# A change to a kernel

A Trainium2 kernel in raw Bass. Each change is traced through the code before it is run; then its result is given, and at the end why.

## The inputs

From the reference program:

~~~python
kernel_name = 'mk_seq_preln_d1_jaxref_r8_2e1bd5'
_drawn_inputs = setup_inputs
def setup_inputs(seed: int=0):
    np.random.seed(seed)
    _w = jnp.asarray
    def _L0_attn_setup():
        import math
        import jax, jax.numpy as jnp
        import numpy as np
        H = 16
        EPS = 1e-06
        def _rmsnorm(x, w):
            xf = x.astype(jnp.float32)
            y = xf * jax.lax.rsqrt(jnp.mean(xf * xf, axis=-1, keepdims=True) + EPS)
            return (y * w).astype(x.dtype)
        key = jax.random.key(seed)
        ks = jax.random.split(key, 4)
        B, S, D = (4, 192, 256)
        return {'x': jax.random.normal(ks[0], (B, S, D), jnp.float32), 'w_qkv': jax.random.normal(ks[1], (D, 3 * D), jnp.float32) * (1.0 / math.sqrt(D)), 'b_qkv': jnp.zeros((3 * D,), jnp.float32), 'q_ln_w': jnp.ones((D,), jnp.float32), 'k_ln_w': jnp.ones((D,), jnp.float32), 'w_out': jax.random.normal(ks[2], (D, D), jnp.float32) * (1.0 / math.sqrt(D)), 'b_out': jnp.zeros((D,), jnp.float32)}
    _L0_attn_in = _L0_attn_setup()
    def _L0_ffn_setup():
        import jax, jax.numpy as jnp
        import numpy as np
        HIDDEN = 256
        INTER = 688
        LUT_SIZE = 16
        def _ghost_linear(x, idx, lut):
            w = lut[idx]
            return jnp.einsum('bsh,oh->bso', x, w)
        key = jax.random.key(seed)
        k_x, k_lut, k_g, k_u, k_d = jax.random.split(key, 5)
        x = jax.random.normal(k_x, (2, 512, HIDDEN), dtype=jnp.float32)
        lut = jax.random.normal(k_lut, (LUT_SIZE,), dtype=jnp.float32) * 0.02
        gate_idx = jax.random.randint(k_g, (INTER, HIDDEN), 0, LUT_SIZE, dtype=jnp.int32)
        up_idx = jax.random.randint(k_u, (INTER, HIDDEN), 0, LUT_SIZE, dtype=jnp.int32)
        down_idx = jax.random.randint(k_d, (HIDDEN, INTER), 0, LUT_SIZE, dtype=jnp.int32)
        return {'x': x, 'lut': lut, 'gate_idx': gate_idx, 'up_idx': up_idx, 'down_idx': down_idx}
    _L0_ffn_in = _L0_ffn_setup()
    _d = {'L0_attn_x': _L0_attn_in['x'], 'L0_attn_w_qkv': _L0_attn_in['w_qkv'], 'L0_attn_b_qkv': _L0_attn_in['b_qkv'], 'L0_attn_q_ln_w': _L0_attn_in['q_ln_w'], 'L0_attn_k_ln_w': _L0_attn_in['k_ln_w'], 'L0_attn_w_out': _L0_attn_in['w_out'], 'L0_attn_b_out': _L0_attn_in['b_out'], 'L0_ffn_lut': _L0_ffn_in['lut'], 'L0_ffn_gate_idx': _L0_ffn_in['gate_idx'], 'L0_ffn_up_idx': _L0_ffn_in['up_idx'], 'L0_ffn_down_idx': _L0_ffn_in['down_idx']}
    _x0 = _d['L0_attn_x']
    _d['L0_attn_x'] = jax.random.normal(jax.random.fold_in(jax.random.key(seed), 1), (4, 1024, 256), dtype=_x0.dtype)
    del _x0
    return _d
def setup_inputs(seed=0):
    import zlib
    import numpy as np
    out = dict(_drawn_inputs(seed))
    spreads = {'L0_attn_b_qkv': (0.0, 0.1),
     'L0_attn_q_ln_w': (1.0, 0.6),
     'L0_attn_k_ln_w': (1.0, 0.587),
     'L0_attn_b_out': (0.0, 0.1)}
    factors = {}
    for name, (base, spread) in spreads.items():
        noise = np.random.default_rng([zlib.crc32(name.encode()), seed]).standard_normal(out[name].shape)
        drawn = base * np.exp(spread * noise) if base else spread * noise
        out[name] = jnp.asarray(drawn.astype(out[name].dtype))
    for name, factor in factors.items():
        out[name] = (out[name] * factor).astype(out[name].dtype)
    return out
~~~

## The kernel

This version passes the check below. Parts that the changes do not touch are left out, as marked.

~~~python
import struct
from contextlib import ExitStack
import concourse.bass as bass
from concourse import mybir
F32 = mybir.dt.float32
F32R = mybir.dt.float32r
BF16 = mybir.dt.bfloat16
I32 = mybir.dt.int32
ALU = mybir.AluOpType
ACT = mybir.ActivationFunctionType
AX_X = mybir.AxisListType.X
P = 128
BANK = 512
# ... lines 14 to 16 left out
class Tally:
    def __init__(self, eng):
        self.eng, self.seen = eng, {}
    def __call__(self, sem, by=1):
        name = sem.name
        self.seen[name] = (sem, self.seen.get(name, (sem, 0))[1] + by)
        return self.seen[name][1]
    def count(self, sem):
        return self.seen.get(sem.name, (sem, 0))[1]
    def settle(self):
        self.eng.drain()
        for sem, n in self.seen.values():
            self.eng.sem_inc(sem, -n)
        self.seen = {}
def layer_kernel(nc, x, w_qkv, b_qkv, q_ln_w, k_ln_w, w_out, b_out, lut, gate_idx, up_idx, down_idx, out):
    B, S, D = x.shape
    H = 16
    HD = D // H
    INTER = gate_idx.shape[0]
    NLUT = lut.shape[0]
    KD = D // P
    RT = S // P
    GH = 4
    NG = H // GH
    QC = 256
    NQC = S // QC
# ... lines 43 to 45 left out
    KROWS = NTERM * HD
    SROWS = KROWS + 3
    OC = (INTER + P - 1) // P
    OCP = OC * P
    LAST = INTER - (OC - 1) * P
    WCOLS = 2 * KD * OCP + OC * D
    UP0, DOWN0 = KD * OCP, 2 * KD * OCP
    NCH = WCOLS // BANK
    LUTB = NCH // (B - 1)
# ... lines 55 to 60 stand in the diff
    CHUNK_END = {UNITS.index((qc, 2 * qc + 1)): qc for qc in range(NQC)}
    def is_diag(l):
        qc, kt = UNITS[l]
        return kt >= 2 * qc
# ... lines 65 to 79 left out
    FILL_LEAD = 6
# ... lines 81 to 98 left out
    def place_jobs(carry, nxt):
        jobs = {u: [] for u in range(NG * NU)}
        if carry:
            for u, job in zip([0, 2, 5, 6], TAIL, strict=True):
                jobs[u].append(job + ("before",))
        for g in range(NG):
            for l, qc in CHUNK_END.items():
                u = NU * g + l + (4 if qc == NQC - 2 else 3)
                if u < NG * NU:
                    jobs[u].append(("C", g, qc))
            if g < NG - 1 or nxt:
                jobs[NU * g + CUT_UNIT + 1].append(("N", (g + 1) % NG))
        if nxt:
            free = [u for u in range(STATS_UNITS[-1] + 2, 3 * NU - FILL_LEAD - 7) if not jobs[u]]
            for u, step in zip(free, STEPS, strict=False):
                jobs[u] += step
            assert len(free) >= len(STEPS)
        for t, u in zip(range(EARLY_V, RT), [1, 3, 6, 8, 14, 15], strict=True):
            jobs[u].append(("V", t))
        g0 = (NG - 1) * NU
        for u, job in [(5, ("OT", 0)), (6, ("OP", 0)), (7, ("OP", 1)), (9, ("OT", 1)), (10, ("OP", 2)),
                       (11, ("OP", 3)), (16, ("OT", 2)), (17, ("OP", 4)), (18, ("OP", 5))]:
            jobs[g0 + u].append(job)
# ... lines 122 to 134 stand in the diff
                  for carry, nxt in ((False, True), (True, True), (True, False))}
    with ExitStack() as ctx:
        def sb(name, shape, dt=F32):
            return ctx.enter_context(nc.sbuf_tensor(name, shape, dt))
        def sem(name):
            return ctx.enter_context(nc.semaphore(name))
        ident = sb("ident", [P, P])
        identb = sb("identb", [P, P], BF16)
        causal = sb("causal", [P, BANK], BF16)
        wqkv = sb("wqkv", [P, KD, 3 * D])
        wout = sb("wout", [P, KD, D])
# ... lines 146 to 151 left out
        xnT = sb("xnT", [P, KD, S])
        stats = sb("stats", [P, RT, 6])
# ... lines 154 to 170 left out
        attn = sb("attn", [P, RT, D])
# ... lines 172 to 175 left out
        wlook = sb("wlook", [P, WCOLS])
# ... lines 177 to 188 left out
        whi = sb("whi", [P, WCOLS], F32R)
        wlo = sb("wlo", [P, WCOLS], F32R)
        xTh = sb("xTh", [P, 2, KD, CH], F32R)
        xTl = sb("xTl", [P, 2, KD, CH], F32R)
# ... lines 193 to 195 left out
        x2_dram = nc.dram_tensor("x2_scratch", (B * S, D), F32, kind="Internal").ap()
        sc = ctx.enter_context(nc.psum_tensor("sc", [P, 2, GH, QC], F32))
        mx = ctx.enter_context(nc.psum_tensor("mx", [P, 2, BANK], F32))
        ov = ctx.enter_context(nc.psum_tensor("ov", [P, BANK], F32))
        ms = ctx.enter_context(nc.psum_tensor("ms", [P, BANK], F32))
# ... lines 201 to 203 left out
        class Banks:
            def __init__(self):
                self.turn, self.turns = 0, None
            def of(self, *use):
                if self.turns is None:
                    k = self.turn % len(PROLOGUE)
                    self.turn += 1
                    return k, PROLOGUE[k]
                k = self.turns[use]
                return k, RING[k]
# ... lines 214 to 218 left out
        xin_used = sem("xin_used")
        xn_ready, xn_free = sem("xn_ready"), sem("xn_free")
        bank_free = [sem(f"bank_free{i}") for i in range(4)]
        misc_act, misc_dve = sem("misc_act"), sem("misc_dve")
        var_ready, rstd_ready = sem("var_ready"), sem("rstd_ready")
# ... lines 224 to 235 left out
        x2_ready = sem("x2_ready")
        x2_stored = [sem("x2_stored0"), sem("x2_stored1")]
        picked_ready, picked_free, lut_done = sem("picked_ready"), sem("picked_free"), sem("lut_done")
# ... lines 239 to 246 stand in the diff
        f_y_ready, f_y_free, f_out_ready = sem("f_y_ready"), sem("f_y_free"), sem("f_out_ready")
        f_stored = [sem("f_stored0"), sem("f_stored1")]
        x_rows = x.rearrange("b (t p) d -> b p t d", p=P)
        x_flat = x.rearrange("b s d -> (b s) d")
        out_flat = out.rearrange("b s d -> (b s) d")
        x2f = xin[:, :, :].rearrange("p (c t) d -> p c t d", c=2)
# ... lines 253 to 259 stand in the diff
        idx_gub = probs[:, :, :, :].rearrange("p a h q -> p (a h q)").bitcast(BF16)[:, 0:2 * OC * D].rearrange("p (g c d) -> p g c d", g=2, c=OC)
        idx_downb = attn[:, :, :].rearrange("p t d -> p (t d)").bitcast(BF16)[:, 0:KD * INTER].rearrange("p (h n) -> p h n", h=KD)
        IDX_BANKS = []
        for i in range(2):
            for k in range(KD):
                IDX_BANKS.append((P, (i * KD + k) * OCP, INTER,
                                  [idx_gub[0:min(P, INTER - c * P), i, c, k * P:(k + 1) * P] for c in range(OC)]))
        for c0, c1 in ((0, 4), (4, OC - 1), (OC - 1, OC)):
            rows = min(P, INTER - c0 * P)
            IDX_BANKS.append((rows, DOWN0 + c0 * D, (c1 - c0) * D,
                              [idx_downb[:, h, c * P:c * P + rows] for c in range(c0, c1) for h in range(KD)]))
        bias_row = attn[0:3, 0:4, :].rearrange("p a d -> p (a d)")
        bias_rest = attn[0:3, 4:8, :].rearrange("p a d -> p (a d)")
        bias_cut = parts[0:3, :, 0, :]
        GB = [scf[:, 0:BANK], scf[:, BANK:2 * BANK]]
        UB = [scf[:, 2 * BANK:3 * BANK], scf[:, 3 * BANK:4 * BANK]]
        YB = [mx[:, 0, :], mx[:, 1, :]]
        TB = [ov[:, :], ms[:, :]]
        block = ctx.enter_context(nc.Block())
        @block.sync
        def _(sp):
            n = Tally(sp)
            sp.dma_start(bias_row[:, 0:3 * D], b_qkv.partition_broadcast(3)).then_inc(bias_in, 16)
            sp.dma_start(bias_row[:, 3 * D:], b_out.partition_broadcast(3)).then_inc(bias_in, 16)
            sp.dma_start(xin[:, :, :], x_rows[0]).then_inc(x_in, 16)
            sp.dma_start(wqkv[:, :, :], w_qkv.rearrange("(k p) n -> p k n", p=P)).then_inc(weights_in, 16)
            sp.wait_ge(bias_cut_ready, 1)
            for i in range(3):
                sp.dma_start(bias[i:i + 1, :], bias_cut[i:i + 1, i, :]).then_inc(bias_placed, 16)
            sp.dma_start(lnw[:, 0:D], q_ln_w.partition_broadcast(P)).then_inc(consts_in, 16)
            sp.dma_start(lnw[:, D:], k_ln_w.partition_broadcast(P)).then_inc(consts_in, 16)
            sp.dma_start(wout[:, :, :], w_out.rearrange("(k p) n -> p k n", p=P)).then_inc(weights_in, 16)
            sp.dma_start(lut_sb[:, :], lut.partition_broadcast(P)).then_inc(consts_in, 16)
            def parts_out(quarters):
                for i in quarters:
                    sp.wait_ge(parts_ready, n(parts_ready))
                    cols = slice(i * S // 4, (i + 1) * S // 4)
                    sp.dma_start(parts_dram[:, :, :, cols].rearrange("i a p s -> p i a s"),
                                 parts[:, :, :, cols]).then_inc(parts_stored, 16)
                if 3 in quarters:
                    sp.wait_ge(parts_stored, n(parts_stored, 4 * 16))
            def stack(g):
                p0 = (g % 2) * (GH * HD)
                for dst, half, terms in ((qs[g], g // 2, Q_PART), (ks[g], 2 + g // 2, K_PART)):
                    for j, part in enumerate(terms):
                        sp.dma_start(dst[HD * j:HD * (j + 1), :, :],
                                     parts_dram[part, half, p0:p0 + GH * HD, :].rearrange("(h d) s -> d h s", h=GH)
                                     ).then_inc(stack_ready[g], 16)
            def shift(g):
                sp.wait_ge(mcutT_ready, n(mcutT_ready))
                for i in range(3):
                    sp.dma_start(qs[g][KROWS + i:KROWS + i + 1, :, :].rearrange("p h (t n) -> p (h t) n", n=P),
                                 mcutT[32 * i:32 * (i + 1), :]).then_inc(shift_ready, 16)
            def x2_out(r0, t):
                sp.wait_ge(x2_ready, n(x2_ready))
                sp.dma_start(x2_dram[bass.ds(r0 + t * P, P), :], x2t[:, t % 2, :]).then_inc(x2_stored[t % 2], 16)
            sp.sem_inc(stack_free, 1)
            parts_out(range(4))
            for g in range(NG - 1):
                stack(g)
            shift(0)
            def body(b, carry, nxt):
# ... lines 322 to 327 stand in the diff
                    for t in (RT - 2, RT - 1):
                        x2_out((b - 1) * S, t)
                shift(1)
# ... lines 331 to 333 left out
                if nxt:
                    sp.wait_ge(stack_free, n(stack_free))
# ... lines 336 to 338 left out
                if nxt:
                    sp.wait_ge(stack_free, n(stack_free))
                    stack(1)
                    sp.wait_ge(stack_free, n(stack_free))
                    stack(2)
                else:
                    sp.wait_ge(stack_free, n(stack_free, NG - 1))
                r0 = b * S
                for t in range(2):
                    sp.dma_start(xres[:, t, :], x_flat[bass.ds(r0 + t * P, P), :]).then_inc(xres_in[t], 16)
                for t in range(RT - 2 if nxt else RT):
# ... lines 350 to 352 left out
                    if t + 2 < RT:
                        sp.dma_start(xres[:, t % 2, :],
                                     x_flat[bass.ds(r0 + (t + 2) * P, P), :]).then_inc(xres_in[t % 2], 16)
                n.settle()
            n.settle()
            body(0, False, True)
# ... lines 359 to 369 stand in the diff
                    for t in range(TC):
                        sp.wait_ge(f_out_ready, n(f_out_ready))
                        sp.dma_start(out_flat[bass.ds(r0 + t * P, P), :], yt[:, t % 2, :]).then_inc(f_stored[t % 2], 16)
                    if more:
                        sp.wait_ge(f_x2_used, n(f_x2_used))
                        sp.dma_start(x2f[:, c], x2_dram[bass.ds(r0 + 2 * CH, CH), :].rearrange("(t p) d -> p t d", p=P)
                                     ).then_inc(f_x2_in[c], 16)
                n.settle()
            with sp.Fori(0, NCHUNK // 2 - 1) as i:
# ... lines 379 to 381 left out
        def _(pool):
            n = Tally(pool)
            nc.gpsimd.memset(ident[:, :], 0.0).then_inc(pool_self, 1)
# ... lines 385 to 395 left out
            pool.drain().then_inc(made, 1)
            def last_part(t):
                pool.wait_ge(p2_ready, n(p2_ready))
                r = rest[:, t % 2, :].rearrange("p (a r) -> p a r", a=4)
                cols = slice(t * P, (t + 1) * P)
                nc.gpsimd.tensor_tensor(parts[:, 2, :, cols], r, parts[:, 1, :, cols],
                                        ALU.subtract).then_inc(rest_free, 1)
                if t % 2 == 1:
                    pool.drain().then_inc(parts_ready, 1)
            def roots_of_rows(m):
                pool.wait_ge(var_ready, n(var_ready))
                nc.gpsimd.tensor_tensor(rstd[:, 0:m], var[:, 0:m], minus_half[:, 0:m], ALU.pow).then_inc(rstd_ready, 1)
# ... lines 408 to 413 left out
            pool.sem_inc(pool_self, -3)
# ... lines 415 to 426 left out
            n.settle()
            def body(b, carry, nxt):
                jobs = place_jobs(carry, nxt)
                step = 0
                for u in range(NG * NU):
# ... lines 432 to 437 left out
                    for job in jobs.get(u - 2, []):
                        if job[0] == "T":
                            last_part(job[1])
                    for job in jobs.get(u - 1, []):
                        if job[0] == "K":
# ... lines 443 to 448 stand in the diff
                        w = wlook[:, bass.ds((b * LUTB + i) * BANK, BANK)]
                        nc.gpsimd.tensor_tensor(w, w, picked[:, step % 2, :], ALU.add).then_inc(picked_free, 1)
                        step += 1
                n.settle()
# ... lines 453 to 462 stand in the diff
                n.settle()
            roots_of_rows(TC)
        @block.scalar
        def _(act):
            n = Tally(act)
            def x_part(t):
                act.wait_ge(misc_act, n(misc_act))
                k, m = banks.of("X", t)
                nc.scalar.copy(xnT[:, :, t * P:(t + 1) * P],
                               m[:, 0:D].rearrange("p (k r) -> p k r", k=KD)).then_inc(bank_free[k], 1)
            def v_part(t):
                act.wait_ge(misc_act, n(misc_act))
                k, m = banks.of("V", t)
                nc.scalar.copy(vaug[:, t, :, 0:HD],
                               m[:, 0:D].rearrange("p (h c) -> p h c", h=H)).then_inc(bank_free[k], 1)
            def qk_part(i, t):
                act.wait_ge(misc_act, n(misc_act))
                k, m = banks.of("QK"[i], t)
                nc.scalar.copy(qkraw[:, t % 2, i * D:(i + 1) * D], m[:, 0:D])
                last = nc.scalar.activation(sqj[:, i, :], m[:, 0:D], ACT.Square, accum_out=ss[:, t % 2, i:i + 1])
                if i == 0:
                    last.then_inc(bank_free[k], 1)
                else:
                    last.then_inc(ss_ready, 1)
                    act.drain().then_inc(bank_free[k], 1)
            def t_part(t):
                act.wait_ge(misc_act, n(misc_act))
# ... lines 490 to 496 left out
            banks = Banks()
            full = (OC - 1) * P
            for i, src in enumerate((gate_idx, up_idx)):
                act.dma_start(idx_gu[:, i, 0:OC - 1, :], src[0:full, :].rearrange("(c p) d -> p c d", p=P)).then_inc(idx_in, 16)
                act.dma_start(idx_gu[0:LAST, i, OC - 1, :], src[full:, :]).then_inc(idx_in, 16)
# ... lines 502 to 516 left out
            for i in range(2):
                nc.scalar.copy(idx_gub[:, i, 0:OC - 1, :], idx_gu[:, i, 0:OC - 1, :])
                nc.scalar.copy(idx_gub[0:LAST, i, OC - 1, :], idx_gu[0:LAST, i, OC - 1, :])
            nc.scalar.copy(idx_downb[:, :, :], idx_down[:, :, :]).then_inc(idx_cast, 1)
            for seq, (rows, c0, cols, _) in enumerate(IDX_BANKS):
                act.wait_ge(idx_bank, seq + 1)
                nc.scalar.copy(idxT[0:rows, c0:c0 + cols],
                               PROLOGUE[seq % 4].bitcast(BF16)[0:rows, 0:cols]).then_inc(idx_bank_free, 1)
            act.wait_ge(vaug_made, 1)
            banks.turns = START_TURNS
# ... lines 527 to 532 stand in the diff
                def out_chunk(u):
                    act.wait_ge(av_done, u + 1)
                    c = u // NU * NQC + CHUNK_END[u % NU]
                    nc.scalar.copy(oT[:, c % 2, :], ov[:, 0:QC]).then_inc(oT_ready, 1)
                def job_part(job):
                    kind = job[0]
                    if kind == "V":
                        v_part(job[1])
                    elif kind == "X":
                        x_part(job[1])
                    elif kind in "QK":
# ... lines 544 to 549 stand in the diff
                        nc.scalar.copy(attnT[:, :, :, :].rearrange("p t k r -> p (t k r)"), m).then_inc(bank_free[k], 1)
                for u in range(NG * NU):
                    l = u % NU
                    if u >= 2:
# ... lines 554 to 562 left out
                    for job in jobs.get(u - 2, []):
                        if job[0] == "T":
                            second_part(job[1])
                    for job in jobs.get(u - 1, []):
                        job_part(job)
                for job in jobs[NG * NU - 1]:
                    job_part(job)
                out_chunk(NG * NU - 1)
                for job in [] if nxt else TAIL:
                    job_part(job)
                n.settle()
# ... lines 574 to 597 stand in the diff
            ffn_pair(False)
        @block.vector
        def _(dve):
            n = Tally(dve)
# ... lines 602 to 604 left out
            def signal(s):
                nc.vector.engine_nop().then_inc(s, 1)
            banks = Banks()
            nc.vector.memset(ones3[:, :], 1.0)
            nc.vector.memset(mfull[:, :], LEAST)
            for c in [k * OCP for k in range(2 * KD)]:
                nc.vector.memset(idxT[:, c + INTER:c + OCP], -1.0)
            nc.vector.memset(idxT[:, DOWN0 + (OC - 1) * D:], -1.0)
# ... lines 613 to 619 left out
            nc.vector.tensor_tensor(bias_cut[:, 2, :], bias_rest[:, :], bias_cut[:, 1, :],
                                    ALU.subtract).then_inc(bias_cut_ready, 1)
            def rows_var(m):
                own()
                for t in range(m):
                    nc.vector.bn_aggr(mv[:, t, :], stats[:, t, :])
                own()
                nc.vector.tensor_scalar(var[:, 0:m], mv[:, 0:m, 1], 1e-5, None, ALU.add).then_inc(var_ready, 1)
            def normed(to, row, t):
                return nc.vector.tensor_scalar(to, row, mv[:, t, 0:1], rstd[:, t:t + 1], ALU.subtract, ALU.mult)
# ... lines 630 to 636 left out
            def norm_tile(t):
                if t == 0:
                    dve.wait_ge(rstd_ready, n(rstd_ready))
                dve.wait_ge(xn_free, n(xn_free))
                normed(xn[:, t % 2, :], xin[:, t, :], t).then_inc(xn_ready, 1)
                if t == RT - 1:
                    signal(xin_used)
            def qk_norm(t):
                dve.wait_ge(rs_ready, n(rs_ready))
                for i in range(2):
                    last = nc.vector.scalar_tensor_tensor(
                        out=qkn[:, i * D:(i + 1) * D], in0=qkraw[:, t % 2, i * D:(i + 1) * D],
                        scalar=rs[:, t % 2, i:i + 1], in1=lnw[:, i * D:(i + 1) * D], op0=ALU.mult, op1=ALU.mult)
                last.then_inc(qkn_ready, 1)
            def t_part(t):
# ... lines 652 to 654 left out
                nc.vector.tensor_tensor(rest[:, t % 2, :].rearrange("p (a r) -> p a r", a=4),
                                        m.rearrange("p (a r) -> p a r", a=4),
                                        parts[:, 0, :, t * P:(t + 1) * P], ALU.subtract).then_inc(bank_free[k], 1)
                signal(r1_ready)
            def fill_part(group, f):
# ... lines 660 to 662 left out
                for qt, k0, w, col, diag in pieces:
                    src = m[:, col:col + w]
                    at = slice(h * RT + qt, h * RT + qt + 1)
                    if diag:
                        last = nc.vector.tensor_tensor_reduce(
                            out=maxj[:, k, col:col + w], in0=src, in1=causal[:, BANK - w:], scale=1.0, scalar=LEAST,
                            op0=ALU.add, op1=ALU.max, accum_out=mdiag[:, at])
                    else:
                        last = nc.vector.reduce_max(mfull[:, at], src, AX_X)
                last.then_inc(bank_free[k], 1)
            def cut_maxima():
# ... lines 674 to 684 left out
                nc.vector.tensor_tensor(mcut[:, 2, :], mrest[:, 1, :], mcut[:, 1, :],
                                        ALU.subtract).then_inc(mcut_ready, 1)
            def n_part(group):
                dve.wait_ge(misc_dve, n(misc_dve))
                k, m = banks.of("N", group)
                nc.vector.tensor_copy(mcutT[0:96, :], m[0:96, 0:P // 2].bitcast(BF16)).then_inc(bank_free[k], 1)
                signal(mcutT_ready)
            dve.sem_inc(xn_free, 2)
            dve.sem_inc(rest_free, 2)
# ... lines 694 to 701 left out
            for step in STEPS:
                for kind, t in step:
# ... lines 704 to 707 left out
                    if kind == "R":
                        qk_norm(t)
                    elif kind == "T":
                        t_part(t)
                    else:
                        banks.of(kind, t)
            n.settle()
            banks.turns = START_TURNS
# ... lines 716 to 718 left out
            n_part(0)
            for f in EARLY:
                fill_part(1, f)
            dve.sem_inc(picked_free, 2)
# ... lines 723 to 728 stand in the diff
                step = 0
                def job_part(job):
                    kind = job[0]
                    if kind == "T":
# ... lines 733 to 738 stand in the diff
                        g, qc = job[1:3]
                        dve.wait_ge(misc_dve, n(misc_dve))
                        k, m = banks.of(*job)
                        o = m[:, 0:2 * P].rearrange("p (t h c) -> p t h c", t=2, h=GH)
                        nc.vector.reciprocal(rden[:, qc % 2, :, :], o[:, :, :, HD])
                        own()
                        nc.vector.tensor_tensor(
                            attn[:, 2 * qc:2 * qc + 2, g * GH * HD:(g + 1) * GH * HD].rearrange("p t (h c) -> p t h c", h=GH),
                            o[:, :, :, 0:HD], rden[:, qc % 2, :, :].unsqueeze(3).broadcast_to([P, 2, GH, HD]),
                            ALU.mult).then_inc(bank_free[k], 1)
                    elif kind == "OP":
                        t = job[1]
                        dve.wait_ge(x2_stored[t % 2], n(x2_stored[t % 2], 16))
                        dve.wait_ge(xres_in[t % 2], n(xres_in[t % 2], 16))
                        dve.wait_ge(misc_dve, n(misc_dve))
                        k, m = banks.of(*job)
                        nc.vector.tensor_tensor(x2t[:, t % 2, :], m[:, 0:D], xres[:, t % 2, :],
                                                ALU.add).then_inc(bank_free[k], 1)
                        signal(x2_ready)
                for u in range(NG * NU):
# ... lines 759 to 768 left out
                    for job in [job for v in range(NG * NU) if max(v - 2, soon) == u for job in jobs[v]]:
                        if job[0] == "X":
                            norm_tile(job[1])
                    if nxt and l in LUT_UNITS:
                        i, j = step % LUTB, step // LUTB
                        dve.wait_ge(picked_free, n(picked_free))
                        nc.vector.tensor_scalar(picked[:, step % 2, :], idxT[:, bass.ds((b * LUTB + i) * BANK, BANK)],
# ... lines 776 to 778 left out
                for job in jobs[NG * NU - 1] + ([] if nxt else TAIL):
                    job_part(job)
                n.settle()
            body(0, False, True)
            with dve.Fori(1, B - 1) as b:
                body(b, True, True)
# ... lines 785 to 827 stand in the diff
                                                ALU.mult).then_inc(f_gu_free, 1)
# ... lines 829 to 836 stand in the diff
                        nc.vector.tensor_tensor(yt[:, t % 2, :], YB[t % 2][:, 0:D], x2f[:, c, t, :],
                                                ALU.add).then_inc(f_y_free, 1)
                        signal(f_out_ready)
                    if more:
                        signal(f_x2_used)
                n.settle()
# ... lines 843 to 845 left out
            for i in range(2):
                dve.wait_ge(f_stored[i], n(f_stored[i], 16))
        @block.tensor
        def _(pe):
            n = Tally(pe)
            banks, reads = Banks(), {}
            def take(*use):
                k, m = banks.of(*use)
                pe.wait_ge(bank_free[k], n(bank_free[k]))
                reads[use] = k, n.count(bank_free[k]) + 1
                return m
            def evacuated(*use):
                k, count = reads[use]
                pe.wait_ge(bank_free[k], count)
            def transpose_rows(t):
                m = take("X", t)
                pe.wait_ge(xn_ready, n(xn_ready))
                for h in range(KD):
                    last = nc.tensor.transpose(m[:, h * P:(h + 1) * P], xn[:, t % 2, h * P:(h + 1) * P], ident[:, :])
                last.then_inc(misc_act, 1)
            def project(kind, t):
# ... lines 867 to 869 left out
                for h in range(KD):
                    last = nc.tensor.matmul(m[:, 0:D], xnT[:, h, t * P:(t + 1) * P], wqkv[:, h, c0:c0 + D],
                                            start=False, stop=h == KD - 1)
                    if kind == "Q" and h == 0:
                        last.then_inc(xn_free, 1)
                last.then_inc(misc_act, 1)
# ... lines 876 to 878 left out
            def transpose_qk(t):
                m = take("T", t)
                pe.wait_ge(qkn_ready, n(qkn_ready))
                for a in range(4):
                    last = nc.tensor.transpose(m[:, a * P:(a + 1) * P], qkn[:, a * P:(a + 1) * P], ident[:, :])
                last.then_inc(misc_act, 1)
            def fill(group, f):
# ... lines 886 to 888 left out
                for qt, k0, w, col, _ in pieces:
                    last = nc.tensor.matmul(m[:, col:col + w], qs[g][0:KROWS, h, qt * P:(qt + 1) * P],
                                            ks[g][0:KROWS, h, k0:k0 + w], start=True, stop=True)
                last.then_inc(fill_ready, 1)
# ... lines 893 to 897 left out
            def scores(g, l, u):
# ... lines 899 to 903 left out
                for h in range(GH):
                    last = nc.tensor.matmul(sc[:, u % 2, h, 0:w], ks[g][0:SROWS, h, kt * P:(kt + 1) * P],
                                            qs[g][0:SROWS, h, q0:q0 + w], start=True, stop=True)
                last.then_inc(sc_ready, 1)
            for k in range(4):
                pe.sem_inc(bank_free[k], 1)
# ... lines 910 to 926 left out
            pe.sem_inc(idx_read, 1)
            for seq, (rows, _, _, blocks) in enumerate(IDX_BANKS):
# ... lines 929 to 931 left out
                for block in blocks:
                    last = nc.tensor.transpose(m[0:rows, col:col + block.shape[0]], block,
                                               identb[0:block.shape[0], 0:block.shape[0]])
                    col += block.shape[0]
                last.then_inc(idx_bank, 1)
            pe.wait_ge(idx_bank_free, len(IDX_BANKS))
            pe.wait_ge(stack_ready[0], n(stack_ready[0], 2 * NTERM * 16))
            banks.turns = START_TURNS
# ... lines 940 to 945 left out
            for f in EARLY:
                fill(1, f)
                if f == 2:
                    scores(0, 0, 0)
# ... lines 950 to 955 stand in the diff
                total = NG * NU
                def job_part(job):
                    kind = job[0]
                    if kind == "V":
                        project("V", job[1])
                    elif kind == "X":
                        transpose_rows(job[1])
                    elif kind == "Q":
                        queries(job[1])
                    elif kind == "K":
                        project("K", job[1])
                    elif kind == "T":
                        if job[1] == 0:
                            pe.wait_ge(stack_ready[NG - 1], n(stack_ready[NG - 1], 2 * NTERM * 16))
# ... lines 970 to 975 stand in the diff
                        if (g, qc) == (NG - 1, NQC - 1):
                            pe.wait_ge(oT_ready, n(oT_ready))
                        for i in range(2):
                            last = nc.tensor.transpose(m[:, i * P:(i + 1) * P],
                                                       oT[:, (g * NQC + qc) % 2, i * P:(i + 1) * P], ident[:, :])
                        last.then_inc(misc_dve, 1)
                    elif kind == "OT":
                        evacuated("C", NG - 1, *job[1:])
                        m = take(*job)
                        for i in range(2):
                            for k in range(KD):
                                last = nc.tensor.transpose(m[:, (i * KD + k) * P:(i * KD + k + 1) * P],
                                                           attn[:, 2 * job[1] + i, k * P:(k + 1) * P], ident[:, :])
                        last.then_inc(misc_act, 1)
                    elif kind == "OP":
# ... lines 991 to 993 left out
                        for k in range(KD):
                            last = nc.tensor.matmul(m[:, 0:D], attnT[:, job[1] % 2, k, :], wout[:, k, :],
                                                    start=False, stop=k == KD - 1)
                        last.then_inc(misc_dve, 1)
                for u in range(total):
                    g, l = divmod(u, NU)
                    fills = fills_of(u, nxt)
# ... lines 1001 to 1008 left out
                    if is_diag(l):
                        pe.sem_inc(exp_diag, 1)
# ... lines 1011 to 1025 left out
                    for h in range(GH):
                        last = nc.tensor.matmul(ov[32 * h:32 * (h + 1), QC - w:QC],
                                                vaug[:, kt, g * GH + h, :], probs[:, u % 2, h, 0:w],
                                                start=kt == 0, stop=kt == 2 * qc + 1)
                        if h == 0 and l == NU - 3:
                            last.then_inc(stack_free, 1)
                    last.then_inc(av_done, 1)
                    some_fills(len(fills))
# ... lines 1034 to 1037 left out
                n.settle()
            body(0, False, True)
            with pe.Fori(1, B - 1) as b:
                body(b, True, True)
# ... lines 1042 to 1059 stand in the diff
            def weight(at, width, high):
                return (whi if high else wlo)[:, at:at + width]
            def ffn_pair(more):
# ... lines 1063 to 1068 stand in the diff
                            for i, (k, wh, xh) in enumerate(terms):
# ... lines 1070 to 1077 stand in the diff
                                t = 2 * p + i
                                if 0 in pieces:
                                    pe.wait_ge(f_y_free, n(f_y_free))
                                for oc in pieces:
                                    if t == 0:
                                        pe.wait_ge(f_h_ready, n(f_h_ready))
                                    for j, (hh, wh) in enumerate(((1, 1), (0, 1), (1, 0))):
                                        last = nc.tensor.matmul(YB[i][:, 0:D], (hhi if hh else hlo)[:, oc, t * P:(t + 1) * P],
                                                                weight(DOWN0 + oc * D, D, wh), start=oc == 0 and j == 0,
                                                                stop=oc == OC - 1 and j == 2)
                                if OC - 1 in pieces:
                                    last.then_inc(f_y_ready, 1)
                    if ahead:
                        pe.wait_ge(f_xT_ready, n(f_xT_ready, 2))
                n.settle()
# ... lines 1093 to 1097 left out
def kernel(**inputs):
# ... lines 1099 to 1104 left out
    for name in _INS:
        a = _np.ascontiguousarray(inputs[name])
        arrays[f"in_{name}_dram"] = a
        args.append(nc.dram_tensor(f"in_{name}_dram", a.shape, _mybir.dt.from_np(a.dtype), kind="ExternalInput").ap())
    shape = inputs['L0_attn_x'].shape
    args.append(nc.dram_tensor("out_0_dram", shape, _mybir.dt.float32, kind="ExternalOutput").ap())
# ... lines 1111 to 1113 left out
~~~

## The check

Each version is built for the chip and then run in the instruction-level simulator with its race detector on. The run must end, and the outputs must be finite and agree with the reference within bounds. A version can fail by a data race, a semaphore race, a deadlock, NaN or inf, wrong values, a read of memory that it has not written, or a refusal by the build. The simulator fills memory that was never written with NaN and refuses most reads of bytes that still belong to an earlier tile. The race detector takes semaphore waits and drains, with what follows from them, as order. Queue order serves between TensorE's matmuls and transposes, except in the row-tile case below; on another engine it does not order a compute instruction's write after an earlier compute instruction's read, whatever the distance. It also counts as data races, when nothing orders them, two engines on one PSUM bank and 32-partition quadrant, reads included; two matmuls from different row tiles of one tiling mode into one bank and quadrant; and two Pool instructions in which different Q7 cores both read or both write the same 16 partitions, the cores being counted from each operand's start partition. A wait on an engine's compute instruction covers its earlier compute instructions. Most reads of SBUF or PSUM bytes last written under another tensor's name are refused, padding included.

## Change 1, to the kernel above

~~~diff
--- before.py
+++ after.py
@@ -55,6 +55,7 @@
     assert S == 4 * D and NCH % (B - 1) == 0 and RT == 8 and KD == 2 and D == 256
     CH = 512
     NCHUNK = B * S // CH
+    AHEAD = {OC - 2: 0, OC - 1: 1}
     TC = CH // P
     UNITS = [(qc, kt) for qc in range(NQC) for kt in range(2 * qc + 2)]
     NU = len(UNITS)
@@ -122,13 +123,19 @@
         if nxt:
             jobs[g0 + 13].append(("V", 0))
             jobs[g0 + 19].append(("V", 1))
+        else:
+            for u, job in [(-6, ("S", 0)), (-3, ("FN", 0)), (0, ("FT", 0)), (1, ("FT", 1))]:
+                jobs[g0 + u].append(job)
+            for i in range(NCH):
+                jobs[g0 - FILL_LEAD + i].append(("W", i))
         return jobs
+    NO_BANK = ("R", "S", "FN", "W")
     NRING = 3
     def turns(uses):
         return {use: i % NRING for i, use in enumerate(uses)}
     def unit_uses(u, carry, nxt):
         fills = [("fill", g, f) for g, f in fills_of(u, nxt)]
-        return fills[:1] + [job for job in place_jobs(carry, nxt)[u] if job[0] != "R"] + fills[1:]
+        return fills[:1] + [job for job in place_jobs(carry, nxt)[u] if job[0] not in NO_BANK] + fills[1:]
     START_TURNS = turns([("fill", 0, f) for f in range(NF)] + [("N", 0)] + [("V", t) for t in range(EARLY_V)]
                         + [("fill", 1, f) for f in EARLY])
     BODY_TURNS = {(carry, nxt): turns([use for u in range(NG * NU) for use in unit_uses(u, carry, nxt)] + TAIL)
@@ -239,8 +246,7 @@
         dve_self, pool_self = sem("dve_self"), sem("pool_self")
         f_x2_in = [sem("f_x2_in0"), sem("f_x2_in1")]
         f_x2_used = sem("f_x2_used")
-        f_w_ready, f_w_hi = sem("f_w_ready"), sem("f_w_hi")
-        stacks_read = sem("stacks_read")
+        f_w_hi = sem("f_w_hi")
         f_xn_ready = sem("f_xn_ready")
         f_tr_ready, f_xhi_ready, f_xT_ready = sem("f_tr_ready"), sem("f_xhi_ready"), sem("f_xT_ready")
         f_gu_ready, f_silu_ready, f_gu_free, f_h_ready = sem("f_gu_ready"), sem("f_silu_ready"), sem("f_gu_free"), sem("f_h_ready")
@@ -253,7 +259,7 @@
         silu = probs[:, :, :, :].rearrange("p a h q -> p a (h q)")[:, :, 0:CH]
         hf = xnT[:, :, 0:CH]
         yt = x2t
-        xnf = attn[:, 0:TC, :]
+        xnf = [xnT[:, t // 2, S // 2 + t % 2 * D:S // 2 + (t % 2 + 1) * D] for t in range(TC)]
         idx_i = wlook[:, :].bitcast(I32)
         idx_gu = idx_i[:, 0:2 * OC * D].rearrange("p (g c d) -> p g c d", g=2, c=OC)
         idx_down = idx_i[:, 2 * OC * D:2 * OC * D + KD * INTER].rearrange("p (h n) -> p h n", h=KD)
@@ -322,6 +328,11 @@
                 if nxt:
                     sp.wait_ge(xin_used, n(xin_used))
                     sp.dma_start(xin[:, :, :], x_rows[b + 1]).then_inc(x_in, 16)
+                else:
+                    sp.wait_ge(xin_used, n(xin_used))
+                    for c in range(2):
+                        sp.dma_start(x2f[:, c], x2_dram[c * CH:(c + 1) * CH, :].rearrange("(t p) d -> p t d", p=P)
+                                     ).then_inc(f_x2_in[c], 16)
                 sp.wait_ge(stack_free, n(stack_free))
                 stack(NG - 1)
                 if carry:
@@ -359,11 +370,6 @@
             with sp.Fori(1, B - 1) as b:
                 body(b, True, True)
             body(B - 1, True, False)
-            for c in range(2):
-                sp.wait_ge(f_x2_used, n(f_x2_used))
-                sp.dma_start(x2f[:, c], x2_dram[c * CH:(c + 1) * CH, :].rearrange("(t p) d -> p t d", p=P)
-                             ).then_inc(f_x2_in[c], 16)
-            n.settle()
             def ffn_pair(i, more):
                 for c in range(2):
                     r0 = (2 * i + c) * CH
@@ -443,6 +449,8 @@
                             roots_of_qk(job[1])
                     if nxt and u == STATS_UNITS[-1] + 1:
                         roots_of_rows(RT)
+                    if ("S", 0) in jobs.get(u - 1, []):
+                        roots_of_rows(TC)
                     if nxt and l in LUT_UNITS:
                         i = step % LUTB
                         pool.wait_ge(picked_ready, n(picked_ready))
@@ -453,10 +461,8 @@
             body(0, False, True)
             with pool.Fori(1, B - 1) as b:
                 body(b, True, True)
+            pool.drain().then_inc(lut_done, 1)
             body(B - 1, True, False)
-            pool.drain().then_inc(lut_done, 1)
-            roots_of_rows(TC)
-            n.settle()
             with pool.Fori(0, NCHUNK // 2 - 1) as i:
                 roots_of_rows(TC)
                 roots_of_rows(TC)
@@ -527,6 +533,9 @@
             for t in range(EARLY_V):
                 v_part(t)
             n.settle()
+            def x_high(c, p, bank):
+                nc.scalar.copy(xTh[:, c, :, 2 * p * P:2 * (p + 1) * P].rearrange("p k (t r) -> p t k r", t=2),
+                               bank.rearrange("p (t k r) -> p t k r", t=2, k=KD)).then_inc(f_xhi_ready, 1)
             def body(b, carry, nxt):
                 jobs = place_jobs(carry, nxt)
                 banks.turns = BODY_TURNS[carry, nxt]
@@ -544,6 +553,12 @@
                         qk_part("QK".index(kind), job[1])
                     elif kind == "T":
                         t_part(job[1])
+                    elif kind == "FT":
+                        act.wait_ge(misc_act, n(misc_act))
+                        x_high(0, job[1], banks.of(*job)[1])
+                    elif kind == "W":
+                        cols = slice(job[1] * BANK, (job[1] + 1) * BANK)
+                        nc.scalar.copy(whi[:, cols], wlook[:, cols]).then_inc(f_w_hi, 1)
                     elif kind == "OT":
                         act.wait_ge(misc_act, n(misc_act))
                         k, m = banks.of(*job)
@@ -574,24 +589,16 @@
             body(0, False, True)
             with act.Fori(1, B - 1) as b:
                 body(b, True, True)
+            act.wait_ge(lut_done, 1)
             body(B - 1, True, False)
-            def x_high(c, p):
-                act.wait_ge(f_tr_ready, n(f_tr_ready))
-                nc.scalar.copy(xTh[:, c, :, 2 * p * P:2 * (p + 1) * P].rearrange("p k (t r) -> p t k r", t=2),
-                               TB[p].rearrange("p (t k r) -> p t k r", t=2, k=KD)).then_inc(f_xhi_ready, 1)
-            act.wait_ge(lut_done, 1)
-            act.wait_ge(stacks_read, 1)
-            nc.scalar.copy(whi[:, :], wlook[:, :]).then_inc(f_w_hi, 1)
-            for p in range(2):
-                x_high(0, p)
-            n.settle()
             def ffn_pair(more):
                 for c in range(2):
                     for oc in range(OC):
+                        if oc in AHEAD and (more or c == 0):
+                            act.wait_ge(f_tr_ready, n(f_tr_ready))
+                            x_high(1 - c, AHEAD[oc], TB[AHEAD[oc]])
                         act.wait_ge(f_gu_ready, n(f_gu_ready))
                         nc.scalar.activation(silu[:, oc % 2, :], GB[oc % 2], ACT.Silu).then_inc(f_silu_ready, 1)
-                        if oc in (2, 4) and (more or c == 0):
-                            x_high(1 - c, oc // 2 - 1)
                 n.settle()
             with act.Fori(0, NCHUNK // 2 - 1) as i:
                 ffn_pair(True)
@@ -723,6 +730,22 @@
             for i in range(2):
                 dve.sem_inc(x2_stored[i], 16)
             n.settle()
+            def chunk_stats(c):
+                dve.wait_ge(f_x2_in[c], n(f_x2_in[c], 16))
+                for t in range(TC):
+                    nc.vector.bn_stats(stats[:, t, :], x2f[:, c, t, :])
+                rows_var(TC)
+            def norm_rows(c):
+                dve.wait_ge(rstd_ready, n(rstd_ready))
+                for t in range(TC):
+                    normed(xnf[t], x2f[:, c, t, :], t).then_inc(f_xn_ready, 1)
+            def x_low(c, p, bank):
+                dve.wait_ge(f_xhi_ready, n(f_xhi_ready))
+                cols = slice(2 * p * P, 2 * (p + 1) * P)
+                return nc.vector.tensor_tensor(xTl[:, c, :, cols].rearrange("p k (t r) -> p t k r", t=2),
+                                               bank.rearrange("p (t k r) -> p t k r", t=2, k=KD),
+                                               xTh[:, c, :, cols].rearrange("p k (t r) -> p t k r", t=2).bitcast(F32),
+                                               ALU.subtract)
             def body(b, carry, nxt):
                 jobs = place_jobs(carry, nxt)
                 banks.turns = BODY_TURNS[carry, nxt]
@@ -733,6 +756,17 @@
                         t_part(job[1])
                     elif kind == "R":
                         qk_norm(job[1])
+                    elif kind == "S":
+                        chunk_stats(0)
+                    elif kind == "FN":
+                        norm_rows(0)
+                    elif kind == "FT":
+                        k, m = banks.of(*job)
+                        x_low(0, job[1], m).then_inc(bank_free[k], 1)
+                    elif kind == "W":
+                        dve.wait_ge(f_w_hi, n(f_w_hi))
+                        cols = slice(job[1] * BANK, (job[1] + 1) * BANK)
+                        nc.vector.tensor_tensor(wlo[:, cols], wlook[:, cols], whi[:, cols].bitcast(F32), ALU.subtract)
                     elif kind == "N":
                         n_part(job[1])
                     elif kind == "C":
@@ -785,43 +819,18 @@
             body(B - 1, True, False)
             for i in range(2):
                 dve.wait_ge(x2_stored[i], n(x2_stored[i], 16))
-            dve.wait_ge(lut_done, 1)
-            signal(stacks_read)
-            signal(f_x2_used)
-            signal(f_x2_used)
-            def chunk_stats(c):
-                dve.wait_ge(f_x2_in[c], n(f_x2_in[c], 16))
-                for t in range(TC):
-                    nc.vector.bn_stats(stats[:, t, :], x2f[:, c, t, :])
-                rows_var(TC)
-            def norm_rows(c):
-                dve.wait_ge(rstd_ready, n(rstd_ready))
-                for t in range(TC):
-                    normed(xnf[:, t, :], x2f[:, c, t, :], t).then_inc(f_xn_ready, 1)
-            def x_low(c, p):
-                dve.wait_ge(f_xhi_ready, n(f_xhi_ready))
-                cols = slice(2 * p * P, 2 * (p + 1) * P)
-                nc.vector.tensor_tensor(xTl[:, c, :, cols].rearrange("p k (t r) -> p t k r", t=2),
-                                        TB[p].rearrange("p (t k r) -> p t k r", t=2, k=KD),
-                                        xTh[:, c, :, cols].rearrange("p k (t r) -> p t k r", t=2).bitcast(F32),
-                                        ALU.subtract).then_inc(f_xT_ready, 1)
-            for i in range(2):
                 dve.sem_inc(f_stored[i], 16)
-            chunk_stats(0)
-            norm_rows(0)
-            dve.wait_ge(f_w_hi, 1)
-            nc.vector.tensor_tensor(wlo[:, :], wlook[:, :], whi[:, :].bitcast(F32), ALU.subtract).then_inc(f_w_ready, 1)
-            x_low(0, 0)
-            x_low(0, 1)
             n.settle()
             def ffn_pair(more):
                 for c in range(2):
                     ahead = more or c == 0
                     for oc in range(OC):
-                        if ahead and oc == 0:
+                        if ahead and oc == OC - 4:
                             chunk_stats(1 - c)
-                        if ahead and oc == 1:
+                        if ahead and oc == OC - 3:
                             norm_rows(1 - c)
+                        if ahead and oc in AHEAD:
+                            x_low(1 - c, AHEAD[oc], TB[AHEAD[oc]]).then_inc(f_xT_ready, 1)
                         dve.wait_ge(f_silu_ready, n(f_silu_ready))
                         nc.vector.tensor_tensor(hf[:, oc % 2, :], silu[:, oc % 2, :], UB[oc % 2], ALU.mult)
                         nc.vector.tensor_tensor(hhi[:, oc, :], silu[:, oc % 2, :], UB[oc % 2],
@@ -829,8 +838,6 @@
                         own()
                         nc.vector.tensor_tensor(hlo[:, oc, :], hf[:, oc % 2, :], hhi[:, oc, :].bitcast(F32),
                                                 ALU.subtract).then_inc(f_h_ready, 1)
-                        if ahead and oc in (2, 4):
-                            x_low(1 - c, oc // 2 - 1)
                     for t in range(TC):
                         dve.wait_ge(f_stored[t % 2], n(f_stored[t % 2], 16))
                         dve.wait_ge(f_y_ready, n(f_y_ready))
@@ -950,6 +957,13 @@
                     scores(0, 1, 1)
             evacuated("V", EARLY_V - 1)
             n.settle()
+            def transpose_pair(p, bank, done):
+                for i in range(2):
+                    pe.wait_ge(f_xn_ready, n(f_xn_ready))
+                    for k in range(KD):
+                        last = nc.tensor.transpose(bank[:, (i * KD + k) * P:(i * KD + k + 1) * P],
+                                                   xnf[2 * p + i][:, k * P:(k + 1) * P], ident[:, :])
+                last.then_inc(done, 1)
             def body(b, carry, nxt):
                 jobs = place_jobs(carry, nxt)
                 banks.turns = BODY_TURNS[carry, nxt]
@@ -970,6 +984,8 @@
                         transpose_qk(job[1])
                     elif kind == "N":
                         transpose_maxima(job[1])
+                    elif kind == "FT":
+                        transpose_pair(job[1], take(*job), misc_act)
                     elif kind == "C":
                         g, qc = job[1:3]
                         m = take(*job)
@@ -1042,18 +1058,6 @@
             body(B - 1, True, False)
             for k in range(NRING):
                 pe.wait_ge(bank_free[k], 1)
-            def transpose_pair(c, p):
-                for i in range(2):
-                    t = 2 * p + i
-                    pe.wait_ge(f_xn_ready, n(f_xn_ready))
-                    for k in range(KD):
-                        last = nc.tensor.transpose(TB[p][:, (i * KD + k) * P:(i * KD + k + 1) * P],
-                                                   xnf[:, t, k * P:(k + 1) * P], ident[:, :])
-                last.then_inc(f_tr_ready, 1)
-            transpose_pair(0, 0)
-            transpose_pair(0, 1)
-            pe.wait_ge(f_w_ready, 1)
-            pe.wait_ge(f_xT_ready, n(f_xT_ready, 2))
             pe.sem_inc(f_gu_free, 2)
             pe.sem_inc(f_y_free, 2)
             n.settle()
@@ -1063,6 +1067,8 @@
                 for c in range(2):
                     ahead = more or c == 0
                     for oc in range(OC):
+                        if ahead and oc in AHEAD:
+                            transpose_pair(AHEAD[oc], TB[AHEAD[oc]], f_tr_ready)
                         pe.wait_ge(f_gu_free, n(f_gu_free))
                         for col0, dst in ((0, GB[oc % 2]), (UP0, UB[oc % 2])):
                             terms = [(k, wh, xh) for k in range(KD) for wh, xh in ((1, 1), (0, 1), (1, 0))]
@@ -1070,8 +1076,6 @@
                                 last = nc.tensor.matmul(dst, weight(col0 + k * OCP + oc * P, P, wh), (xTh if xh else xTl)[:, c, k, :],
                                                         start=i == 0, stop=i == len(terms) - 1)
                         last.then_inc(f_gu_ready, 1)
-                        if ahead and oc in (1, 3):
-                            transpose_pair(1 - c, oc // 2)
                     for p in range(TC // 2):
                         for pieces in (range(OC - 1), range(OC - 1, OC)):
                             for i in range(2):
~~~

### Trace

1. Hunks in order.
- `AHEAD = {OC - 2: 0, OC - 1: 1}`; OC = 6, so {4: 0, 5: 1}.
- `place_jobs`, last body: new jobs S, FN, FT0, FT1, W0..W(NCH-1); `NO_BANK` keeps R, S, FN, W out of the bank turns.
- Semaphores `f_w_ready`, `stacks_read` removed.
- `xnf` moves from `attn` to columns 512..1023 of `xnT`.
- SP: the two first `x2f` loads move into the last body behind `xin_used`; the waits on `f_x2_used` go.
- Pool: `roots_of_rows(TC)` tied to job S; `lut_done` raised before the last body.
- ACT: `x_high` takes a bank; jobs FT, W; `lut_done` wait before the last body; `x_high` moves ahead of the silu at oc 4, 5.
- DVE: jobs S, FN, FT, W; waits and signals of the old FFN prologue removed; stats, norm, `x_low` at oc 2, 3, 4/5.
- PE: job FT; waits on `f_w_ready`, `f_xT_ready` removed; `transpose_pair` at oc 4, 5.

2. Numbers. NQC = 4, NU = 2+4+6+8 = 20, g0 = 60. OCP = 768, WCOLS = 3072 + 1536 = 4608, NCH = 9, LUTB = 3. S sits at unit 54, FN at 57, FT0 at 60, FT1 at 61, W0..W8 at 54..62. All are keys of `jobs`. No buffer is added.

3. `xin_used` in the last SP body. `norm_tile` signals it once per sequence, at `t == RT - 1`: the prologue, then bodies 0, 1, 2, four signals if the left-out prologue calls it. SP waited in bodies 0, 1, 2 only, three waits, and `settle` subtracts 1 each time. The new wait in body 3 takes the fourth signal, which follows the last read of `xin` by `normed`. Earlier reads of `xin` by DVE are covered by it. The overwrite of `xin` through `x2f` is ordered and the count balances.

4. Are `x2_dram` rows 0..1023 stored before the new loads read them? They are sequence 0: tiles 0..5 stored in body 0, tiles 6, 7 by the carry in body 1. Each OP job does `dve.wait_ge(x2_stored[t % 2], ...16)` for the previous store of that slot. The OP jobs of body 1 (tiles 0 and 1 of sequence 1) wait for the stores of tiles 6 and 7 of sequence 0. The `xin_used` signal of body 2 comes after those DVE waits, so the reads are ordered.

5. Job S and the roots. DVE runs `chunk_stats(0)` behind `f_x2_in[0] >= 16`, raises `var_ready`; Pool at u = 55 waits and raises `rstd_ready`; FN waits for it. One each, matched. Pool's old `roots_of_rows(TC)` after the body is removed, so the total stays 1 + 6 + 1 = 8 chunks. Overwriting `rstd` follows the last `normed` of body 2 through `var_ready`. `f_x2_in[1]` holds 16 until `chunk_stats(1)` in the first pair, as the load was issued in the body.

6. FN writes `xnT[:, 0:2, 512:1024]`, rows 4..7 of both halves, under the same tensor name. Last readers: V projections `range(EARLY_V, RT)` at units 1..15 of this body (EARLY_V = 2 from the strict zip). DVE's C jobs wait on `misc_dve` from PE transposes later than unit 15, for example ("C", 1, 0) at 20+1+3 = 24. A wait on a PE instruction covers the earlier ones, so the write at unit 57 is behind those reads. With `nxt` false there are no V jobs at g0+13, g0+19. `hf = xnT[:, :, 0:CH]` is disjoint from `xnf`.

7. FT. PE: `take` waits `bank_free[k]`, `f_xn_ready` 1..4, four transposes fill 512 fp32 columns, raises `misc_act`. ACT copies, raises `f_xhi_ready`; DVE reads the same bank only after that and frees it. The two engines are serial on the bank. Order of `misc_act`: PE issues FT0, FT1, then OT0 at 65; ACT walks `jobs.get(u - 1)` in the same order. Unit 60 holds only FT; ("C", 2, 3) lies at 40+19+3 = 62. Could PE stall? PE at unit 60 needs FN of unit 57, which needs Pool's root, which needs S of unit 54; W on DVE needs ACT's W of the same unit. All point backwards in unit order. The DVE and PE lines that dispatch jobs per unit are left out.

8. W. ACT waits `lut_done`, raised by a Pool drain after the last add into `wlook`; body 3 has no LUT work since the test is `nxt and l in LUT_UNITS`. DVE reads `wlook` and `whi` behind `f_w_hi`, so it inherits that order. Nine increments, nine waits. Do `whi`, `wlo`, `xTh`, `xTl` share bytes with attention buffers? The old wait on `stacks_read` suggests an overlay, and W0 is placed at `g0 - FILL_LEAD`, which would be the point at which early stacks are finished. The lines around the allocation, 177 to 188 and 193 to 195, are left out; the printed `sb(...)` calls show separate tensors. This is not decidable from the printed lines.

9. Removed PE waits. `wlo` (last write W8, unit 62) and `xTl` carry no semaphore of their own now. `x_low` raises `bank_free[k]`. After the body PE runs `pe.wait_ge(bank_free[k], 1)` for the three ring banks. Is that 1 a fresh increment? Each bank starts with one credit, each use waits one and frees one, and `settle` subtracts the uses, so the value returns to 1 only when the last use of the bank is freed. The last uses are the TAIL jobs, including OP on DVE, which come after W8 and both `x_low`. That wait covers DVE's earlier writes, and through `f_w_hi` and `f_xhi_ready` ACT's `whi` and `xTh`.

10. The FFN loop, c = 0. DVE: stats at oc 2, norm at oc 3, before the oc 3 product. PE at oc 4: transposes pair 0 needing `f_xn_ready` 1, 2, available once Pool answers. ACT at oc 4 waits `f_tr_ready` 1, copies, then silu. DVE at oc 4 waits `f_xhi_ready` 1, then `f_silu_ready` 5. PE's gate/up at oc 4 needs `f_gu_free` from oc 2, already given. oc 5 repeats with TB[1]. No cycle; PE waits `f_xT_ready` by 2 at the chunk's end, matched by two increments. In the last pair `ahead` is false for c = 1 on all three engines.

11. Reuse in the loop. TB[p] is rewritten one chunk later, after `f_xT_ready`. `xnf` is rewritten at oc 3 of the next chunk, after DVE's `f_y_ready` waits, which follow the transposes. `xTh[:, 1 - c]` was last read by the previous chunk's gate/up; ACT's `f_tr_ready` wait is on a later PE instruction. First use of `ov` and `ms` as TB: DVE's `f_xn_ready` comes after silus that ACT ran after its last `ov` copy. `x2f[:, 1 - c]` is reloaded behind `f_x2_used`, whose two priming signals and two waits were removed together. Stats read it behind `f_x2_in`.

12. `dve.sem_inc(f_stored[i], 16)` joins the loop of `x2_stored` waits; `yt = x2t` is still written only after both waits. `stats` and `mv` are rewritten after `own()` calls and semaphore waits that follow their readers.

13. Weighing. No printed line yields a fault. The riskiest new access that can be traced is PE's read of `wlo` and `xTl` without a dedicated wait, closed by `pe.wait_ge(bank_free[k], 1)` after the TAIL jobs. The open risk is an overlay of `whi`/`wlo`/`xTh` on live attention buffers in unprinted lines, which would appear as a data race or refused read; a bank-turn clash is second. The forecast is a pass.

Verdict before the run: it passes the check (chance of passing: 66 in 100).

### Result

The version passed the check.

## Why change 1 passed

A near version deadlocked:

~~~text
DeadlockException: Deadlock detected!
simulate(): machine quiescent with 49 timeline(s) still parked — deadlock:
  core 0 I-10367: parked on SemWait { wait: SyncWait { sync_type: semaphore, id: 174, ant_name: Some("f_out_ready"), wait_mode: sem_ge_imm, wait_value: Some(1), wait_reg: None }, receive_overhead_ns: 0 }
  core 0 I-1217: parked on SemWait { wait: SyncWait { sync_type: semaphore, id: 122, ant_name: Some("var_ready"), wait_mode: sem_ge_imm, wait_value: Some(2), wait_reg: None }, receive_overhead_ns: 35 }
[cut]
~~~

From that version to this one:

~~~diff
--- before.py
+++ after.py
@@ -247,6 +247,5 @@
         f_x2_in = [sem("f_x2_in0"), sem("f_x2_in1")]
         f_x2_used = sem("f_x2_used")
-        f_w_ready, f_w_hi = sem("f_w_ready"), sem("f_w_hi")
-        stacks_read = sem("stacks_read")
+        f_w_hi = sem("f_w_hi")
         f_xn_ready = sem("f_xn_ready")
         f_tr_ready, f_xhi_ready, f_xT_ready = sem("f_tr_ready"), sem("f_xhi_ready"), sem("f_xT_ready")
@@ -819,4 +818,7 @@
                 body(b, True, True)
             body(B - 1, True, False)
+            for i in range(2):
+                dve.wait_ge(x2_stored[i], n(x2_stored[i], 16))
+                dve.sem_inc(f_stored[i], 16)
             n.settle()
             def ffn_pair(more):
~~~

The place that breaks most easily is the hand-over from the last body to `ffn_pair`, where the change deletes most of DVE's block but keeps `dve.sem_inc(f_stored[i], 16)`. The rule comes from the code. Before each write of `yt`, DVE runs `dve.wait_ge(f_stored[t % 2], n(f_stored[t % 2], 16))`, so the first wait on each slot needs 16. SP raises `f_stored` only by a store issued after `sp.wait_ge(f_out_ready, n(f_out_ready))`, and DVE signals `f_out_ready` only after that write. In the first `ffn_pair` the k-th wait on a slot needs 16k, met by the 16 given in advance plus k-1 stores.

The near version lacks that loop, so `f_stored` is 0 at t = 0 of the first chunk, and DVE and SP wait on each other. The message fits: I-10367 is parked on `f_out_ready` at 1, a semaphore that only SP waits on in the printed code. I-1217 is parked on `var_ready` at 2, Pool's second `roots_of_rows(TC)` of the trip: `chunk_stats(1)` gave 1, and `chunk_stats(0)` at c = 1 is never reached. DVE's own wait is not in the printed part of the message; it is likely `f_stored0`.

The loop's other line, the `x2_stored` wait, puts the write of `yt = x2t` behind the last stores that read `x2t`; dropping it alone is not run.

On a chip. No chip run of this version is shown, and a pass in the simulator leaves that open.

The trace in hindsight. The forecast was right. Steps 9 to 12 decided it. Step 12 saw `dve.sem_inc(f_stored[i], 16)` kept but did not count it as the credit that the first `f_stored` wait needs. Step 7 is false in "Unit 60 holds only FT": `("W", 6)` lands at 54 + 6 = 60 as well; it is in `NO_BANK`, so the bank turns are unaffected. Left-out lines carried step 3 (the prologue's `xin_used` signal), steps 4 and 9 (the contents of `TAIL`), step 7 (job dispatch) and step 8 (allocations). The run settles, for the simulator, step 8's overlay doubt and step 13's bank-turn clash: neither was reported.

To carry over. When a change dissolves the block between two phases of a raw Bass kernel, list each `sem_inc` in it that gives a starting credit, and check that the first wait of the next phase on that semaphore can still be met before its producer has run.
